# A change to a kernel

A Trainium2 kernel in raw Bass. Each change is traced through the code before it is run; then its result is given, and at the end why.

## The inputs

From the reference program:

~~~python
kernel_name = 'mk_xattn_seq_d1_seqx_r8_bf12a1'
~~~

The reference program's inputs, by name, type and shape:

~~~text
x: float32 [32, 128, 128]
ctx_1024: float32 [32, 120, 128]
L0_xattn_sa_wq: float32 [128, 128]
L0_xattn_sa_bq: float32 [128]
L0_xattn_sa_wk: float32 [128, 128]
L0_xattn_sa_bk: float32 [128]
L0_xattn_sa_wv: float32 [128, 128]
L0_xattn_sa_bv: float32 [128]
L0_xattn_sa_wo: float32 [128, 128]
L0_xattn_sa_bo: float32 [128]
L0_xattn_ca_wq: float32 [128, 128]
L0_xattn_ca_bq: float32 [128]
L0_xattn_ca_wk: float32 [128, 128]
L0_xattn_ca_bk: float32 [128]
L0_xattn_ca_wv: float32 [128, 128]
L0_xattn_ca_bv: float32 [128]
L0_xattn_ca_wo: float32 [128, 128]
L0_xattn_ca_bo: float32 [128]
L0_xattn_ln1_g: float32 [128]
L0_xattn_ln1_b: float32 [128]
L0_xattn_ln2_g: float32 [128]
L0_xattn_ln2_b: float32 [128]
L0_xattn_ln3_g: float32 [128]
L0_xattn_ln3_b: float32 [128]
L0_xattn_router_w: float32 [128, 8]
L0_xattn_router_b: float32 [8]
L0_xattn_e_w1: float32 [8, 128, 512]
L0_xattn_e_b1: float32 [8, 512]
L0_xattn_e_w2: float32 [8, 512, 128]
L0_xattn_e_b2: float32 [8, 128]
~~~

## The kernel

This version passes the check below. Parts that the changes do not touch are left out, as marked.

~~~python
import concourse.bass as bass
from concourse import mybir
from contextlib import ExitStack
fp32 = mybir.dt.float32
bf16 = mybir.dt.bfloat16
ALU = mybir.AluOpType
ACT = mybir.ActivationFunctionType
AX = mybir.AxisListType
B, SQ, SK, D, H = 32, 128, 120, 128, 16
HD = D // H
GB = 4
G = B // GB
# ... lines 13 to 21 left out
MASKED = -1e30
SELF, CROSS = 0, 1
KEYS = (SQ, SK)
E_, FF, TOPK = 8, 512, 2
FC = FF // 128
TOK = B * SQ
NTILE = TOK // 128
BLK = 256
RS = TOK + BLK
NULL_ROW = E_ * RS
ROW = D + 1
BLOCKS = TOPK * TOK // BLK + E_ - 1
# ... lines 34 to 41 stand in the diff
    return (CROSS, g - 1) if kind == SELF else (SELF, g + 2)
def exists(g):
    return not isinstance(g, int) or 0 <= g < G
def last_before(kind, g):
    for _ in range(4):
        kind, g = before(kind, g)
        if exists(g):
            return kind, g
    return None
def two_batches_ago(kind, g, b):
    if b >= 2:
        return kind, g, b - 2
    p = last_before(kind, g)
    return None if p is None else (*p, b + 2)
def wait(engine, sem, value):
    if not isinstance(value, int) or value > 0:
        engine.wait_ge(sem, value)
def wait_apart(engine, sem, value, passed):
    if isinstance(value, int):
# ... lines 61 to 63 left out
class Router:
    def __init__(self, nc, sb, slot, sem, name, first, last, x2_all, weights, tables, rows_dram, counts_before, stage,
                 turn_bank, logit_cols, within_cols, total_cols, after=None):
        self.nc, self.first, self.tiles, self.groups = nc, first, last - first, (last - first) // GB
        self.x2, self.weights, self.tables, self.rows_dram = x2_all, weights, tables, rows_dram
        self.counts_before, self.stage, self.turn_bank = counts_before, stage, turn_bank
# ... lines 70 to 72 left out
        self.w8 = {w: sb(f"{name}_{w}", [128, n, E_]) for w in (
# ... lines 74 to 76 left out
        self.chosen = sb(f"{name}_chosen", [128, n, E_], bf16)
        self.ahead = [sb(f"{name}_ahead{i}", [128, n, E_]) for i in range(2)]
        self.slot_f = sb(f"{name}_slot_f", [128, TOPK, n])
        self.slot = slot
        self.sems = after.sems if after else {w: sem(f"route_{w}") for w in self.ENDS}
        self.base = dict.fromkeys(self.ENDS, 0)
        if after:
            for w, end in after.ENDS.items():
                self.base[w] = after.links if w == "step_done" else end * (after.groups if w in self.PER_GROUP else 1)
        self.links = 0
    ENDS = {"step_done": 0, "turned": 1, "copied": 1, "logits_done": 1, "shift_done": 1, "exped": 1, "chosen_done": 1, "gap_done": 1,
            "gap_exped": 1, "counted": 1, "slot_done": 1, "staged": TOPK, "ids_done": TOPK, "scattered": 16 * TOPK * GB, "counts_read": 1}
    PER_GROUP = ("turned", "copied", "logits_done", "staged", "scattered")
    def await_(self, engine, name, value):
# ... lines 91 to 97 stand in the diff
    def logits(self, q):
        pe = self.nc.tensor
        self.await_(pe, "copied", q + 1)
        for j in range(GB):
            at = (GB * q + j) * E_
            mm = pe.matmul(self.logit_cols[:, at:at + E_], self.x2_t[q % 2][:, j * 128:(j + 1) * 128], self.tables["rw"][:], start=True, stop=True)
        mm.then_inc(self.sems["logits_done"], 1)
    def counts(self):
        pe = self.nc.tensor
        self.await_(pe, "chosen_done", 1)
        picks = self.chosen[:].rearrange("p j e -> p (j e)")
        pe.matmul(self.total_cols, self.tables["ones_b"][:], picks, start=True, stop=True)
        pe.matmul(self.within_cols, self.tables["earlier"][:], picks, start=True, stop=True).then_inc(self.sems["counted"], 1)
    def copy_turned(self, q):
        act = self.nc.scalar
        self.await_(act, "turned", q + 1)
        self.await_(act, "logits_done", q - 1)
        act.activation(self.x2_t[q % 2][:], self.turn_bank[q % 2][:], ACT.Copy).then_inc(self.sems["copied"], 1)
    def exp_logits(self):
        act = self.nc.scalar
        self.await_(act, "shift_done", 1)
        act.activation(self.w8["expo"][:], self.w8["shifted_logit"][:], ACT.Exp).then_inc(self.sems["exped"], 1)
    def exp_gap(self):
        act = self.nc.scalar
        self.await_(act, "gap_done", 1)
        act.activation(self.w1["egap"][:], self.w1["gap"][:], ACT.Exp).then_inc(self.sems["gap_exped"], 1)
    def copy_rows(self, q, k):
        at = slice(GB * q, GB * (q + 1))
        self.nc.scalar.activation(self.stage[k][:, at, 0:D], self.x2[:, self.first + GB * q:self.first + GB * (q + 1), :],
                                  ACT.Copy).then_inc(self.sems["staged"], 1)
    def link(self, op):
        self.links += 1
        op.then_inc(self.sems["step_done"], 1)
        self.await_(self.nc.vector, "step_done", self.links)
    def rep(self, ap):
        return ap.unsqueeze(2).to_broadcast([128, self.tiles, E_])
    def rows(self, ap):
        return ap.unsqueeze(1).to_broadcast([128, self.tiles, E_])
    def shift_logits(self):
        v, w8, w1, link = self.nc.vector, self.w8, self.w1, self.link
        self.await_(v, "logits_done", self.groups)
        link(v.tensor_tensor(w8["logit"][:], self.logit_cols.rearrange("p (j e) -> p j e", e=E_), self.rows(self.tables["rb_rows"][:]), ALU.add))
        link(v.tensor_reduce(w1["top"][:], w8["logit"][:], AX.X, ALU.max))
        v.tensor_tensor(w8["shifted_logit"][:], w8["logit"][:], self.rep(w1["top"][:]), ALU.subtract).then_inc(self.sems["shift_done"], 1)
    def choose_best(self):
        v, w8, w1, link, rep = self.nc.vector, self.w8, self.w1, self.link, self.rep
        self.await_(v, "exped", 1)
# ... lines 145 to 162 left out
    def places(self, counts):
        v, w8, link, n, ahead = self.nc.vector, self.w8, self.link, self.tiles, self.ahead
        self.await_(v, "counted", 1)
        totals = self.total_cols.rearrange("p (j e) -> p j e", e=E_)
        if self.counts_before is None:
            v.memset(ahead[0][:, 0], 0.0)
        else:
            v.tensor_copy(ahead[0][:, 0], self.counts_before[:])
        v.tensor_copy(w8["within"][:], self.within_cols.rearrange("p (j e) -> p j e", e=E_))
        link(v.tensor_copy(ahead[0][:, 1:n], totals[:, 0:n - 1]))
        span, now = 1, 0
        while span < n:
            v.tensor_copy(ahead[1 - now][:, 0:span], ahead[now][:, 0:span])
            link(v.tensor_tensor(ahead[1 - now][:, span:n], ahead[now][:, span:n], ahead[now][:, 0:n - span], ALU.add))
            span, now = 2 * span, 1 - now
        v.tensor_tensor(counts[:], ahead[now][:, n - 1], totals[:, n - 1], ALU.add).then_inc(self.sems["counts_read"], 1)
        link(v.tensor_tensor(w8["pos"][:], w8["within"][:], ahead[now][:], ALU.add))
        link(v.tensor_tensor(w8["within"][:], w8["pos"][:], self.rows(self.tables["region"][:]), ALU.add))
        v.tensor_tensor(w8["pos"][:], w8["within"][:], w8["one_a"][:], ALU.mult)
        link(v.tensor_tensor(w8["pick_b"][:], w8["within"][:], w8["one_b"][:], ALU.mult))
        v.tensor_reduce(self.slot_f[:, 0], w8["pos"][:], AX.X, ALU.add)
        link(v.tensor_reduce(self.slot_f[:, 1], w8["pick_b"][:], AX.X, ALU.add))
        v.tensor_copy(self.slot[:], self.slot_f[:]).then_inc(self.sems["slot_done"], 1)
    def weigh(self):
        v, w1, at = self.nc.vector, self.w1, slice(self.first, self.first + self.tiles)
        self.await_(v, "gap_exped", 1)
        self.link(v.tensor_scalar(w1["den"][:], w1["egap"][:], 1.0, None, ALU.add))
        self.link(v.reciprocal(self.weights[:, 0, at], w1["den"][:]))
        v.tensor_tensor(self.weights[:, 1, at], w1["egap"][:], self.weights[:, 0, at], ALU.mult)
# ... lines 192 to 195 left out
    def scatter(self, tiles):
        pool = self.nc.gpsimd
        self.await_(pool, "ids_done", TOPK)
        self.await_(pool, "staged", TOPK * self.groups)
        self.await_(pool, "slot_done", 1)
        for j in tiles:
            for k in range(TOPK):
                pool.indirect_dma_start(self.rows_dram, bass.IndirectOffsetOnAxis(ap=self.slot[:, k, j:j + 1], axis=0),
                                        self.stage[k][:, j, :], None).then_inc(self.sems["scattered"], 16)
def attention(nc, ctx, t, x2_all, banks, weights, tables, rows_dram, counts_early, q_diag_self, second_rows, early_slot, keep_sem):
    sb = lambda n, s, d=fp32: ctx.enter_context(nc.sbuf_tensor(n, s, d))
    both = lambda n, s, d=fp32: [sb(f"{n}_self", s, d), sb(f"{n}_cross", s, d)]
    sem = lambda n: ctx.enter_context(nc.semaphore(n))
    sems = lambda n: [sem(f"{n}_self"), sem(f"{n}_cross")]
    wq, wk, wv, wo = (both(n, [D, D]) for n in ("wq", "wk", "wv", "wo"))
# ... lines 211 to 222 left out
    src_t = [sb("src_t_self", [D, GB * SQ]), sb("src_t_cross", [D, GB * SK])]
# ... lines 224 to 238 left out
    stats = both("stats", [SQ, GB, 6])
    mean_var = both("mean_var", [SQ, GB, 2])
    var_eps = both("var_eps", [SQ, GB])
    rstd = both("rstd", [SQ, GB])
    z = both("z", [SQ, GB, D])
    zg = both("zg", [SQ, GB, D])
    t_bank, n_bank, o_bank, (m0, m1) = banks[0:2], banks[2:4], banks[4:6], banks[6:8]
    VALUES, SUMS, ROWS_OUT = slice(0, 128), slice(128, 256), slice(256, 384)
    q_dram = [nc.dram_tensor(f"q_dram{k}", (D, SLOTS, NT), bf16, kind="Internal").ap() for k in (SELF, CROSS)]
    k_dram = [nc.dram_tensor(f"k_dram{k}", (D, SLOTS, GB * KEYS[k]), bf16, kind="Internal").ap() for k in (SELF, CROSS)]
    passed = sem("passed")
# ... lines 250 to 256 stand in the diff
    first_in, early_in, late_in = sem("first_in"), sem("early_in"), sem("late_in")
    consts = sem("consts")
    const_step = sem("const_step")
    ident_zero, ident_done, earlier_set = sem("ident_zero"), sem("ident_done"), sem("earlier_set")
    x_in = sems("x_in")
    src_done, src_copied = sems("src_done"), sems("src_copied")
    k_done, q_done, v_done = sems("k_done"), sems("q_done"), sems("v_done")
    k_first, q_first = sems("k_first"), sems("q_first")
    k_rest, q_rest = sems("k_rest"), sems("q_rest")
    k_split, q_split = sems("k_split"), sems("q_split")
    k_last, q_last = sems("k_last"), sems("q_last")
    k_stored, q_stored = sems("k_stored"), sems("q_stored")
    packed = [[sem(f"packed_{k}_{h}") for h in range(2)] for k in ("self", "cross")]
    v_copied = sems("v_copied")
# ... lines 271 to 273 left out
    m_turned, m_copied = sems("m_turned"), sems("m_copied")
    shifted = [[sem(f"shifted_{k}_{h}") for h in range(2)] for k in ("self", "cross")]
    t_done, exp_done = sems("t_done"), sems("exp_done")
# ... lines 277 to 286 left out
    def stages(engine, stage):
        stage(SELF, -1)
        engine.wait_ge(early_in, EARLY_LOADS)
        stage(CROSS, -2)
        stage(SELF, 0)
        engine.wait_ge(late_in, LATE_LOADS)
        stage(CROSS, -1)
        stage(SELF, 1)
        stage(CROSS, 0)
        with engine.Fori(2, G - 1) as it:
            stage(SELF, it)
            stage(CROSS, it - 1)
        for it in (G - 1, G):
            stage(SELF, it)
            stage(CROSS, it - 1)
        stage(SELF, G + 1)
# ... lines 303 to 307 left out
    for k, p in ((SELF, "sa"), (CROSS, "ca")):
        into = early_loads if k == SELF else late_loads
        for w, tile in (("wv", wv), ("wo", wo)):
# ... lines 311 to 315 left out
    for w, tile in (("wk", wk), ("wq", wq)):
        late_loads.append((tile[CROSS][:], t[f"L0_xattn_ca_{w}"]))
    for w, tile in (("bq", bq), ("bk", bk)):
        late_loads.append((tile[CROSS][:], t[f"L0_xattn_ca_{w}"].rearrange("(p a) -> p a", a=1)))
# ... lines 320 to 326 left out
    def _(sp):
# ... lines 328 to 330 left out
        def shift_rows(kind, g, half):
            cols = slice(half * HB * SQ, (half + 1) * HB * SQ)
            wait(sp, m_copied[kind], 2 * g + half + 1)
# ... lines 334 to 337 left out
        def stage(kind, g):
            nk, ng = behind(kind, g)
            if isinstance(g, int) and (kind, g) == (SELF, -1):
# ... lines 341 to 346 left out
            if exists(g + 1):
                store(kind, g + 1, KEY, 0, k_first, slice(0, 3))
                store(kind, g + 1, QUERY, 0, q_first, slice(0, 4, 3))
                store(kind, g + 1, QUERY, 0, q_first, slice(5, 6))
                store(kind, g + 1, KEY, 1, k_split, slice(3, 5))
            if exists(ng):
                shift_rows(nk, ng, 0)
# ... lines 354 to 358 left out
            if isinstance(g, int) and (kind, g) == (SELF, -1):
                for dst, src in late_loads:
                    sp.dma_start(dst, src).then_inc(late_in, 16)
        def load_rows(kind, n):
# ... lines 363 to 365 left out
            else:
                wait(sp, src_done[CROSS], n)
# ... lines 368 to 370 left out
        def store(kind, n, what, part, ready, slots):
            parts, dram, stored = what
            wait(sp, ready[kind], n + 1)
            cols = GB * KEYS[kind] if what is KEY else NT
# ... lines 375 to 377 left out
        def load_packed(kind, n):
            g = n - 1
            if isinstance(n, int) and n == 0:
                sp.wait_ge(consts, CONSTS)
            for half in range(2):
                wait_apart(sp, t_done[kind], 16 * g + 8 * (half + 1), passed)
                qc = slice(half * HB * SQ, (half + 1) * HB * SQ)
                kc = slice(half * HB * KEYS[kind], (half + 1) * HB * KEYS[kind])
# ... lines 386 to 393 left out
        for kind in (SELF, CROSS):
            sp.wait_ge(k_stored[kind], 16 * 3 * G)
            sp.wait_ge(q_stored[kind], 16 * 4 * G)
    @block.tensor
    def _(pe):
        pe.wait_ge(first_in, FIRST_LOADS)
        pe.wait_ge(ident_done, 1)
        def turn_shift(kind, g, half, clear):
            clear()
            wait_apart(pe, m_split[kind], 2 * g + half + 1, passed)
            for b in range(half * HB, (half + 1) * HB):
                out = m1[0:SHIFT * H, :].bitcast(bf16)[:, b * SQ:(b + 1) * SQ]
                last = nc.tensor.transpose(out, max_parts[kind][:, b].rearrange("p c r a -> p (c r a)"), ident_b[:])
            last.then_inc(m_turned[kind], 1)
        def stage(kind, g):
            nk, ng = behind(kind, g)
            pk, pg = before(kind, g)
            main = exists(g)
            def m1_clear(use):
                k_, g_, at = kind, g, use
                for _ in range(24):
# ... lines 415 to 418 left out
                    if at == 0 and exists(g_):
                        return wait(pe, m_copied[k_], 2 * g_ + 2)
                    if at == 1 and k_ == CROSS and exists(before(k_, g_)[1]):
# ... lines 422 to 425 left out
                    if at == 3 and exists(behind(k_, g_)[1]):
                        k2, g2 = behind(k_, g_)
                        return wait(pe, m_copied[k2], 2 * g2 + 1)
            for b in range(GB):
                nat = (kind, g, GB - 1) if b == 0 else (nk, ng, b - 1)
                nat_before = (kind, g, GB - 2) if b == 0 else (kind, g, GB - 1) if b == 1 else (nk, ng, b - 2)
                last = (kind, g, b - 1) if b >= 1 else (pk, pg, GB - 1)
                for u in range(NU):
                    if main:
                        if b % HB == 0 and u == 0:
                            wait(pe, shifted[kind][b // HB], 32 * (g + 1))
                        if u >= 2:
                            wait(pe, exp_done[kind], 16 * g + 4 * b + u - 1)
                        elif b >= 1:
                            wait(pe, exp_done[kind], 16 * g + 4 * (b - 1) + u + 3)
                        elif (p := last_before(kind, g)) is not None:
                            wait(pe, exp_done[p[0]], 16 * p[1] + 12 + u + 3)
                        for i in range(2):
                            a = 2 * u + i
                            mm = nc.tensor.matmul(
                                t_bank[u % 2][0:KEYS[kind], i * 256:(i + 1) * 256].rearrange("p (c q) -> p c q", c=2),
                                k_pack[kind][:, a, b * KEYS[kind]:(b + 1) * KEYS[kind]],
                                q_diag[kind][:, a, :, b * SQ:(b + 1) * SQ], start=True, stop=True)
                        mm.then_inc(t_done[kind], 1)
                    if exists(nat[1]):
# ... lines 451 to 456 left out
                            wait(pe, max_done[k_], 16 * g_ + 4 * (b_ - 1) + u + 3)
                        else:
                            p = (kind, g) if exists(g) else last_before(kind, g)
                            if p is not None:
                                wait(pe, max_done[p[0]], 16 * p[1] + 12 + u + 3)
                        bank, keys = n_bank[u % 2], KEYS[k_]
                        if k_ == SELF:
                            nc.tensor.matmul(bank[:], ident_b[:], mask[:].rearrange("p h k -> p (h k)"), start=True, stop=False)
                        for i in range(4):
                            mm = nc.tensor.matmul(bank[:, i * keys:(i + 1) * keys],
                                                  q_diag[k_][0:ROWS, 2 * u + i // 2, i % 2, b_ * SQ:(b_ + 1) * SQ],
                                                  k_pack[k_][0:ROWS, 2 * u + i // 2, b_ * keys:(b_ + 1) * keys],
# ... lines 469 to 474 stand in the diff
                        turn_shift(nk, ng, 0, lambda: m1_clear(3))
                    if u in (1, 2) and exists(last[1]):
                        k_, g_, b_ = last
                        keys = KEYS[k_]
                        if u == 1:
                            if k_ == SELF:
                                wait(pe, select_done, 16 * g_ + 4 * b_ + 4)
                            else:
                                wait(pe, exp_done[k_], 16 * g_ + 4 * b_ + 4)
                            if b_ == 0:
                                wait(pe, v_copied[k_], g_ + 1)
                            if (w := two_batches_ago(*last)) is not None:
                                wait(pe, sum_done[w[0]], 4 * w[1] + w[2] + 1)
                        for c in range(4):
                            for j in range(4):
                                lhs = (v_wide[k_][0:keys, b_, j, 32 * c:32 * c + 32] if u == 1
                                       else head_ones[0:keys, 32 * c:32 * c + 32])
                                mm = nc.tensor.matmul(o_bank[b_ % 2][32 * j:32 * j + 32, VALUES if u == 1 else SUMS], lhs,
                                                      probs[0:keys, b_ % 2, 4 * j + c], start=c == 0, stop=c == 3)
                        if u == 2:
                            mm.then_inc(pvs_done[k_], 1)
                    if u == 1 and exists(ago[1]):
                        k_, g_, b_ = ago
# ... lines 498 to 511 stand in the diff
                        if exists(ng):
                            wait(pe, v_copied[nk], ng + 1)
                        for j in range(GB):
                            mm = nc.tensor.transpose(m0[:, j * keys:(j + 1) * keys], xin[kind][:, j, :], ident[0:keys, 0:keys])
                        mm.then_inc(src_done[kind], 1)
                    if (b, u) == (2, 1) and kind == CROSS and exists(pg):
                        wait(pe, z_done[SELF], pg + 1)
                        m1_clear(1)
                        for j in range(GB):
                            mm = nc.tensor.transpose(m1[:, j * SQ:(j + 1) * SQ], z[SELF][:, j, :], ident[:])
                        mm.then_inc(z_turned, 1)
                    if (b, u) == (2, 2) and exists(g + 1):
                        KT = GB * KEYS[kind]
                        wait(pe, src_copied[kind], g + 2)
                        m1_clear(2)
                        nc.tensor.matmul(m1[:, 0:KT], wk[kind][:], src_t[kind][:, 0:KT], start=True, stop=True).then_inc(k_done[kind], 1)
                    if (b, u) == (2, 3) and exists(g + 1):
                        if kind == CROSS:
# ... lines 530 to 546 stand in the diff
        act.wait_ge(first_in, FIRST_LOADS)
        def copy_shift(kind, g, half):
            cols = slice(half * HB * SQ, (half + 1) * HB * SQ)
            wait(act, m_turned[kind], 2 * g + half + 1)
            nc.scalar.activation(max_t[kind][0:SHIFT * H, cols], m1[0:SHIFT * H, :].bitcast(bf16)[:, cols], ACT.Copy).then_inc(m_copied[kind], 1)
        def stage(kind, g):
            nk, ng = behind(kind, g)
            pk, pg = before(kind, g)
            keys = KEYS[kind]
            for b in range(GB):
                for u in range(NU):
                    if exists(g):
                        if u == 0 and (w := two_batches_ago(kind, g, b)) is not None:
                            wait(act, pvs_done[w[0]], 4 * w[1] + w[2] + 1)
                        wait(act, t_done[kind], 16 * g + 4 * b + u + 1)
                        nc.scalar.activation(probs[0:keys, b % 2, 4 * u:4 * u + 4].rearrange("p h q -> p (h q)"),
                                             t_bank[u % 2][0:keys, :], ACT.Exp, scale=SCORE_SCALE).then_inc(exp_done[kind], 1)
                    if (b, u) == (1, 1) and exists(g):
                        copy_shift(kind, g, 1)
                    if (b, u) == (3, 1) and exists(ng):
                        copy_shift(nk, ng, 0)
                    if (b, u) == (1, 3) and exists(g + 1):
                        wait(act, src_done[kind], g + 2)
                        nc.scalar.activation(src_t[kind][:], m0[:, 0:GB * keys], ACT.Copy).then_inc(src_copied[kind], 1)
                    if (b, u) == (2, 1) and kind == CROSS and exists(pg):
                        wait(act, z_turned, pg + 1)
                        nc.scalar.activation(x1_t[:], m1[:], ACT.Identity, bias=ln_b_col[:], scale=ln_g_col[:]).then_inc(x1_copied, 1)
                    if (b, u) == (2, 2) and exists(g + 1):
                        wait(act, k_done[kind], g + 2)
                        wait(act, k_stored[kind], 16 * 3 * (g + 1))
                        nc.scalar.activation(k_parts[kind][:, 0, 0:GB * keys], m1[:, 0:GB * keys], ACT.Identity,
                                             bias=bk[kind][:]).then_inc(k_first[kind], 1)
                    if (b, u) == (2, 3) and exists(g + 1):
                        wait(act, q_done[kind], g + 2)
                        wait(act, q_stored[kind], 16 * 4 * (g + 1))
                        nc.scalar.activation(q_parts[kind][:, 0, :], m0[:], ACT.Identity, bias=bq[kind][:]).then_inc(q_first[kind], 1)
                    if (b, u) == (3, 0) and exists(g + 1):
                        wait(act, k_rest[kind], g + 2)
                        nc.scalar.activation(k_parts[kind][:, 1, 0:GB * keys], k_res[:, 0:GB * keys], ACT.Copy).then_inc(k_split[kind], 1)
# ... lines 586 to 601 stand in the diff
        nc.vector.memset(q_diag[SELF][:].rearrange("p a c t -> p (a c t)").bitcast(fp32), 0.0).then_inc(consts, 1)
        for kind in (SELF, CROSS):
            nc.vector.memset(k_pack[kind][96:128].rearrange("p a t -> p (a t)"), 1.0).then_inc(consts, 1)
        dve.wait_ge(first_in, FIRST_LOADS)
        def split_shift(kind, g, half):
            hb = slice(half * HB, (half + 1) * HB)
            top = row_max[kind][:, hb].rearrange("p b (a c) -> p b c a", c=2)
            rest = max_rest[:].rearrange("p b (a c) -> p b c a", c=2)
            parts = [max_parts[kind][:, hb, :, r] for r in range(SHIFT)]
            wait(dve, max_done[kind], 16 * g + 8 * (half + 1))
            nc.vector.tensor_copy(parts[0], top).then_inc(m_part[kind], 1)
            wait(dve, m_part[kind], 3 * (2 * g + half) + 1)
# ... lines 614 to 618 left out
        def stage(kind, g):
            nk, ng = behind(kind, g)
            pk, pg = before(kind, g)
            for b in range(GB):
                nat = (kind, g, GB - 1) if b == 0 else (nk, ng, b - 1)
                last = (kind, g, b - 1) if b >= 1 else (pk, pg, GB - 1)
                ago = (kind, g, b - 2) if b >= 2 else (pk, pg, b + 2)
                for u in range(NU):
                    if exists(nat[1]):
                        k_, g_, b_ = nat
                        keys = KEYS[k_]
                        wait(dve, nat_done[k_], 16 * g_ + 4 * b_ + u + 1)
                        nc.vector.tensor_reduce(row_max[k_][:, b_, 4 * u:4 * u + 4],
                                                n_bank[u % 2][:, 0:4 * keys].rearrange("p (h k) -> p h k", h=4),
# ... lines 633 to 646 left out
                    if (b, u) == (1, 1) and exists(ng):
                        keys = KEYS[nk]
                        wait(dve, v_done[nk], ng + 1)
                        for j in range(GB):
                            out = v_wide[nk][0:keys, j].rearrange("p j (c r) -> p j c r", r=40)[:, :, :, 0:HD]
                            op = nc.vector.tensor_tensor(out, m0[0:keys, j * D:(j + 1) * D].rearrange("p (j c i) -> p j c i", j=4, i=HD),
                                                         bv_rows[nk][0:keys].rearrange("p (j c i) -> p j c i", j=4, i=HD), ALU.add)
                        op.then_inc(v_copied[nk], 1)
                    if (b, u) == (0, 3) and exists(g):
                        split_shift(kind, g, 1)
                    if (b, u) == (2, 3) and exists(ng):
                        split_shift(nk, ng, 0)
                    if (b, u) == (2, 3) and exists(g + 1):
                        KT = GB * KEYS[kind]
                        wait(dve, k_first[kind], g + 2)
                        nc.vector.scalar_tensor_tensor(k_res[:, 0:KT], m1[:, 0:KT], bk[kind][:], k_parts[kind][:, 0, 0:KT], ALU.add,
# ... lines 663 to 665 left out
                        wait(dve, pvs_done[k_], 4 * g_ + b_ + 1)
                        nc.vector.reciprocal(recip[:, b_ % 2], o_bank[b_ % 2][:, SUMS]).then_inc(recip_done[k_], 1)
                        wait(dve, recip_done[k_], 4 * g_ + b_ + 1)
                        nc.vector.tensor_tensor(heads_t[:, b_ % 2], o_bank[b_ % 2][:, VALUES], recip[:, b_ % 2],
                                                ALU.mult).then_inc(heads_done[k_], 1)
                    if (b, u) == (2, 0) and exists(pg):
                        wait(dve, rstd_done[pk], pg + 1)
                        for j in range(GB):
                            op = nc.vector.tensor_scalar(z[pk][:, j], summed[pk][:, j], mean_var[pk][:, j, 0:1], rstd[pk][:, j:j + 1],
                                                         ALU.subtract, ALU.mult)
                        op.then_inc(z_done[pk], 1)
                    if (b, u) == (3, 0) and exists(g + 1):
# ... lines 678 to 693 stand in the diff
        nc.gpsimd.memset(ident[:], 0.0).then_inc(ident_zero, 1)
        pool.wait_ge(ident_zero, 1)
        nc.gpsimd.affine_select(out=ident[:], in_=ident[:], compare_op=ALU.not_equal, fill=1.0, base=0,
                                pattern=[[-1, 128]], channel_multiplier=1).then_inc(ident_done, 1)
        nc.gpsimd.memset(mask[:].rearrange("p h k -> p (h k)"), 0.0).then_inc(const_step, 1)
        nc.gpsimd.memset(head_ones[:], 0.0).then_inc(const_step, 1)
        nc.gpsimd.memset(minus_half[:], -0.5)
        for kind in (SELF, CROSS):
            nc.gpsimd.memset(v_wide[kind][:].rearrange("p b j c -> p (b j c)"), 0.0).then_inc(consts, 1)
        pool.wait_ge(const_step, 2)
        nc.gpsimd.affine_select(out=mask[:], in_=mask[:], compare_op=ALU.is_ge, fill=MASKED, base=0,
                                pattern=[[0, 4], [-1, SQ]], channel_multiplier=1).then_inc(consts, 1)
# ... lines 706 to 713 left out
        nc.gpsimd.iota(tables["first_weight"][:], [[-1, E_]], base=E_, channel_multiplier=0,
                       allow_small_or_imprecise_dtypes=True).then_inc(consts, 1)
        nc.gpsimd.iota(tables["region"][:], [[RS, E_]], base=0, channel_multiplier=0,
                       allow_small_or_imprecise_dtypes=True).then_inc(consts, 1)
        nc.gpsimd.memset(q_diag[CROSS][:].rearrange("p a c t -> p (a c t)").bitcast(fp32), 0.0).then_inc(consts, 1)
        def rows(tile):
            return tile[:].unsqueeze(1).to_broadcast([128, GB, D])
        def second_result(g):
            wait_apart(pool, z_done[CROSS], g + 1, passed)
            wait_apart(pool, x2_done, g, passed)
            nc.gpsimd.tensor_tensor(zg[CROSS][:], z[CROSS][:], rows(ln_g_rows[CROSS]), ALU.mult).then_inc(zg_done[CROSS], 1)
            wait_apart(pool, zg_done[CROSS], g + 1, passed)
            nc.gpsimd.tensor_tensor(x2_all[:, bass.ds(g * GB, GB), :], zg[CROSS][:], rows(ln_b_rows[CROSS]), ALU.add).then_inc(x2_done, 1)
        def stage(kind, g):
            nk, ng = behind(kind, g)
            pk, pg = before(kind, g)
            for b in range(GB):
                for u in range(NU):
                    if kind == SELF and exists(g):
                        wait_apart(pool, exp_done[SELF], 16 * g + 4 * b + u + 1, passed)
# ... lines 734 to 745 left out
                    if (b, u) == (0, 0) and isinstance(g, int) and (kind, g) == (CROSS, -1):
                        nc.gpsimd.tensor_tensor(res_rows[:], ln_b_rows[SELF][:], bo_rows[CROSS][:], ALU.add).then_inc(const_step, 1)
                        pool.wait_ge(const_step, 3)
                    if (b, u) == (0, 0) and kind == CROSS and exists(g):
                        wait_apart(pool, z_done[SELF], g + 1, passed)
                        wait_apart(pool, sum_done[CROSS], 4 * g, passed)
                        wait_apart(pool, resid_done[CROSS], g, passed)
                        nc.gpsimd.tensor_tensor(zg[SELF][:], z[SELF][:], rows(ln_g_rows[SELF]), ALU.mult).then_inc(zg_done[SELF], 1)
                        wait_apart(pool, zg_done[SELF], g + 1, passed)
                        nc.gpsimd.tensor_tensor(resid[CROSS][:], zg[SELF][:], rows(res_rows), ALU.add).then_inc(resid_done[CROSS], 1)
                    if kind == CROSS and (b, u) == (1, 0) and exists(g - 1):
                        second_result(g - 1)
                    if kind == SELF and (b, u) == (2, 1) and isinstance(pg, int) and pg == G - 1:
                        second_result(pg)
                    for at, parts, rest, split_done, last_done, cols in (
                            ((3, 0), k_parts, k_res, k_split, k_last, GB * KEYS[kind]),
                            ((3, 1), q_parts, q_res, q_split, q_last, NT)):
                        if (b, u) == at and exists(g + 1):
# ... lines 764 to 776 stand in the diff
    sb = lambda n, s, d=fp32: ctx.enter_context(nc.sbuf_tensor(n, s, d))
    sem = lambda n: ctx.enter_context(nc.semaphore(n))
    i32 = mybir.dt.int32
    w2, b1, b2, moe_in = shared
    block_expert, block_row = counts_tab
    region = tables["region"]
    pad = sb("pad", [128, PADS, BLK // 128, ROW])
    LATE_TILES = NTILE - EARLY_TILES
    NG = LATE_TILES * E_
    router = Router(nc, sb, sb("late_slot", [128, TOPK, LATE_TILES], i32), sem, "late", EARLY_TILES, NTILE, x2_all, weights, tables, rows_dram, counts_early,
                    [sb(f"rb_rows{k}", [128, LATE_TILES, ROW])[:] for k in range(TOPK)],
                    banks[0:2], banks[2][:, 0:NG], banks[3][:, 0:NG], banks[3][:, NG:2 * NG], early)
    count_all = sb("r_count", [128, E_])
    step, consts, tri_set = sem("r_step"), sem("r_consts"), sem("r_tri_set")
    padded, last_count, count_done = sem("r_padded"), sem("r_last_count"), sem("r_count_done")
    jt = sb("r_jt", [1, 16]); nb3 = sb("r_nb3", [1, E_, 16]); nb = sb("r_nb", [1, E_])
    tri = sb("r_tri", [1, E_, E_]); end3 = sb("r_end3", [1, E_, E_]); end = sb("r_end", [1, E_]); start = sb("r_start", [1, E_])
    jb = sb("r_jb", [1, BLOCKS, E_]); past = sb("r_past", [1, BLOCKS, E_]); reached = sb("r_reached", [1, BLOCKS, E_])
    inside = sb("r_inside", [1, BLOCKS, E_]); base8 = sb("r_base8", [1, E_]); at8 = sb("r_at8", [1, BLOCKS, E_]); at8b = sb("r_at8b", [1, BLOCKS, E_])
# ... lines 796 to 798 left out
    pad_at = sb("r_pad_at", [1, E_]); pad_row = sb("r_pad_row", [1, E_], i32)
    CONSTS = 5
    with nc.Block() as block:
        @block.sync
        def _(sp):
# ... lines 804 to 808 left out
            sp.dma_start(rows_dram[NULL_ROW:NULL_ROW + SPARE * BLK].rearrange("(a p) r -> p a r", p=128),
                         pad[:, E_:PADS].rearrange("p n a r -> p (n a) r")).then_inc(padded, 16)
            sp.wait_ge(last_count, 1)
            for e in range(E_):
                at = sp.value_load(pad_row[0:1, e:e + 1], min_val=0, max_val=NULL_ROW - BLK)
                sp.dma_start(rows_dram[bass.ds(at, BLK)].rearrange("(a p) r -> p a r", p=128), pad[:, e]).then_inc(padded, 16)
            sp.wait_ge(padded, 16 * (E_ + 1))
        @block.gpsimd
        def _(pool):
            router.row_ids()
# ... lines 819 to 821 left out
            nc.gpsimd.affine_select(out=tri[:], in_=tri[:], compare_op=ALU.is_ge, fill=0.0, base=0,
                                    pattern=[[1, E_], [-1, E_]], channel_multiplier=0).then_inc(consts, 1)
            nc.gpsimd.iota(jb[:], [[1, BLOCKS], [0, E_]], base=0, channel_multiplier=0, allow_small_or_imprecise_dtypes=True).then_inc(consts, 1)
            nc.gpsimd.iota(pad[:, :, :, D:ROW].bitcast(i32), [[BLK, PADS], [128, BLK // 128], [0, 1]], base=TRASH,
                           channel_multiplier=1).then_inc(consts, 1)
            early.scatter(range(EARLY_SCATTERED, EARLY_TILES))
            router.scatter(range(LATE_TILES))
            router.await_(pool, "scattered", 16 * TOPK * LATE_TILES)
        @block.tensor
        def _(pe):
            for g in range(LATE_TILES // GB):
                router.turn(g)
                if g:
                    router.logits(g - 1)
            router.logits(LATE_TILES // GB - 1)
            router.counts()
        @block.scalar
        def _(act):
            for g in range(LATE_TILES // GB):
                router.copy_turned(g)
            for g in range(LATE_TILES // GB):
                router.copy_rows(g, 0)
            router.exp_logits()
            for g in range(LATE_TILES // GB):
                router.copy_rows(g, 1)
            router.exp_gap()
        @block.vector
        def _(dve):
# ... lines 850 to 856 left out
            router.shift_logits()
            router.choose_best()
            router.choose_second()
            router.places(count_all)
            router.weigh()
            dve.wait_ge(consts, CONSTS)
            router.await_(dve, "counts_read", 1)
# ... lines 864 to 866 left out
            link(v.tensor_tensor(nb3[:], count.unsqueeze(2).to_broadcast([1, E_, 16]), jt[:].unsqueeze(1).to_broadcast([1, E_, 16]), ALU.is_gt))
            link(v.tensor_reduce(nb[:], nb3[:], AX.X, ALU.add))
            link(v.tensor_tensor(end3[:], tri[:], nb[:].unsqueeze(1).to_broadcast([1, E_, E_]), ALU.mult))
            link(v.tensor_reduce(end[:], end3[:], AX.X, ALU.add))
            link(v.tensor_tensor(start[:], end[:], nb[:], ALU.subtract))
            many = lambda ap: ap.unsqueeze(1).to_broadcast([1, BLOCKS, E_])
# ... lines 873 to 882 left out
            link(v.scalar_tensor_tensor(spare[:], jb[:, :, 0], end[:, E_ - 1:E_], used0[:], ALU.subtract, ALU.mult))
# ... lines 884 to 886 left out
            link(v.tensor_scalar(bexp2[:], bexp[:], float(E_ - 1), None, ALU.min))
            v.tensor_copy(block_row[:], brow3[:])
            link(v.tensor_copy(block_expert[:], bexp2[:]))
def experts(nc, ctx, t, x2_all, weights, counts_tab, rows_dram, out, banks, shared, tables):
    sb = lambda n, s, d=fp32: ctx.enter_context(nc.sbuf_tensor(n, s, d))
    sem = lambda n: ctx.enter_context(nc.semaphore(n))
# ... lines 893 to 923 left out
    def is_last(n, r):
        return isinstance(n, int) and 4 * n + r == LAST
    def expert_of(engine, j):
        return engine.value_load(block_expert[0:1, bass.ds(j, 1)], min_val=0, max_val=E_ - 1)
    with nc.Block() as block:
# ... lines 929 to 941 left out
        def _(pe):
            pe.wait_ge(moe_in, 48)
            def turn(n, r):
                j, i = 4 * n + r, r % 2
                pe.wait_ge(x_in[i], 16 * (2 * n + r // 2 + 1))
                wait(pe, x_copied, j - 1)
                for a in range(NT2):
                    mm = nc.tensor.transpose(xb[i][:, a * 128:(a + 1) * 128], xr[i][:, a, 0:D], ident[:])
                mm.then_inc(x_turned, 1)
# ... lines 951 to 959 left out
            def down(n, r):
# ... lines 961 to 964 left out
                for a in range(NT2):
                    for c in range(FC):
                        mm = nc.tensor.matmul(yb[i][:, a * D:(a + 1) * D], hid[i][:, c, a * 128:(a + 1) * 128],
                                              w2[:, bass.ds(e, 1), c, :].rearrange("p a d -> p (a d)"), start=c == 0, stop=c == FC - 1)
                mm.then_inc(down_done, 1)
            def body(n, r):
                if not is_last(n, r):
                    if not is_last(*follower(n, r)):
                        turn(*follower(*follower(n, r)))
                    up(*follower(n, r))
                down(n, r)
            turn(0, 0)
            turn(0, 1)
# ... lines 978 to 1028 left out
    assert G % BUFS == 0
    with ExitStack() as c2:
        sb = lambda n, s, d=fp32: c2.enter_context(nc.sbuf_tensor(n, s, d))
        sem = lambda n: c2.enter_context(nc.semaphore(n))
        y = [sb(f"f_y{g}", [128, TOPK, GB, D]) for g in range(G)]
# ... lines 1034 to 1044 left out
        with nc.Block() as block:
            @block.sync
            def _(sp):
                for g in range(G):
# ... lines 1049 to 1055 left out
                for g in range(G):
                    sp.wait_ge(o_done, g + 1)
                    sp.dma_start(out_v[g], outt[g % BUFS][:]).then_inc(stored[g % BUFS], 16)
                for i in range(BUFS):
                    sp.wait_ge(stored[i], 16 * G // BUFS)
            @block.vector
            def _(dve):
# ... lines 1063 to 1066 left out
                for g in range(G):
# ... lines 1068 to 1086 left out
                offset(G - 1)
            @block.scalar
            def _(act):
                for g in range(G):
# ... lines 1091 to 1097 left out
            def _(pool):
# ... lines 1099 to 1109 left out
                for g in range(G):
                    i = g % BUFS
                    if g + 1 < G:
# ... lines 1113 to 1118 left out
def decoder_layer(nc, t, out):
    with ExitStack() as ctx:
        banks = [ctx.enter_context(nc.psum_tensor(f"bank{i}", [128, 512], fp32)) for i in range(8)]
        x2_all = ctx.enter_context(nc.sbuf_tensor("x2_all", [128, NTILE, D], fp32))
        weights = ctx.enter_context(nc.sbuf_tensor("weights", [128, TOPK, NTILE], fp32))
        tables = [ctx.enter_context(nc.sbuf_tensor(n, [1, BLOCKS], mybir.dt.int32)) for n in ("block_expert", "block_row")]
        rows_dram = nc.dram_tensor("rows_dram", (NULL_ROW + SPARE * BLK, ROW), fp32, kind="Internal").ap()
        sb = lambda n, s, d=fp32: ctx.enter_context(nc.sbuf_tensor(n, s, d))
        constants = {"ident": sb("ident", [128, 128]), "rw": sb("rw", [D, E_]), "rb_rows": sb("rb_rows", [128, E_]),
                     "earlier": sb("earlier", [128, 128], bf16), "ones_b": sb("ones_b", [128, 128], bf16),
                     "first_weight": sb("first_weight", [128, E_]), "region": sb("region", [128, E_])}
        counts_early = sb("counts_early", [128, E_])
        q_diag_self = sb("q_diag_self", [128, NP, 2, NT], bf16)
        second_rows = sb("second_rows", [128, EARLY_TILES, ROW])
        early_slot = sb("early_slot", [128, TOPK, EARLY_TILES], mybir.dt.int32)
        sem = lambda n: ctx.enter_context(nc.semaphore(n))
        with ExitStack() as part:
            early = attention(nc, part, t, x2_all, banks, weights, constants, rows_dram, counts_early, q_diag_self,
                              second_rows, early_slot, sem)
        with ExitStack() as moe:
            sb = lambda n, s: moe.enter_context(nc.sbuf_tensor(n, s, fp32))
            shared = (sb("w2_all", [128, E_, FC, D]), sb("b1_all", [128, E_, FC]), sb("b2_all", [128, E_, D]),
                      moe.enter_context(nc.semaphore("moe_in")))
            with ExitStack() as part:
                routing(nc, part, t, x2_all, weights, tables, rows_dram, banks[0:4], shared, constants, counts_early, early)
# ... lines 1144 to 1160 left out
~~~

## The check

Each version is built for the chip and then run in the instruction-level simulator with its race detector on. The run must end, and the outputs must be finite and agree with the reference within bounds. A version can fail by a data race, a semaphore race, a deadlock, NaN or inf, wrong values, a read of memory that it has not written, or a refusal by the build. The simulator fills memory that was never written with NaN and refuses most reads of bytes that still belong to an earlier tile.

## Change 1, to the kernel above

~~~diff
--- before.py
+++ after.py
@@ -34,8 +34,8 @@
 SPARE = BLOCKS - TOPK * TOK // BLK
 TRASH = TOPK * TOK
 PADS = E_ + SPARE
-EARLY_SCATTERED = 14
-EARLY_TILES = (G - 2) * GB
+EARLY_SCATTERED = 15
+EARLY_TILES = (G - 3) * GB
 def before(kind, g):
     return (CROSS, g - 2) if kind == SELF else (SELF, g + 1)
 def behind(kind, g):
@@ -91,7 +91,7 @@
         wait(engine, self.sems[name], self.base[name] + value)
     def turn(self, q):
         pe, nc = self.nc.tensor, self.nc
-        self.await_(pe, "copied", q - 1)
+        self.await_(pe, "copied", q if self.turn_bank[0] is self.turn_bank[1] else q - 1)
         for j in range(GB):
             mm = pe.transpose(self.turn_bank[q % 2][:, j * 128:(j + 1) * 128], self.x2[:, self.first + GB * q + j, :], self.tables["ident"][:])
         mm.then_inc(self.sems["turned"], 1)
@@ -250,7 +250,7 @@
     idle = q_diag[SELF][:].rearrange("p a c t -> p (a c t)").bitcast(fp32)[:, 0:EARLY_TILES * ROW]
     router = Router(nc, sb, early_slot, keep_sem, "early", 0, EARLY_TILES, x2_all, weights, tables, rows_dram, None,
                     [idle.rearrange("p (j r) -> p j r", r=ROW), second_rows[:]],
-                    t_bank, m1[:, 256:256 + EARLY_TILES * E_], m0[:, 0:EARLY_TILES * E_], m0[:, 256:256 + EARLY_TILES * E_])
+                    [m0, m0], m1[:, 256:256 + EARLY_TILES * E_], m0[:, 0:EARLY_TILES * E_], m0[:, 256:256 + EARLY_TILES * E_])
     EARLY = EARLY_TILES // GB
     def unit_of(kind, g, b, u, *stage):
         return 4 * b + u if isinstance(g, int) and (kind, g) == stage else None
@@ -469,6 +469,16 @@
                                                   start=k_ == CROSS, stop=k_ == CROSS or i == 3)
                         mm.then_inc(nat_done[k_], 1)
                     ago = (kind, g, b - 2) if b >= 2 else (pk, pg, b + 2)
+                    if (b, u) == (1, 1) and exists(ng):
+                        keys = KEYS[nk]
+                        wait(pe, q_first[nk], ng + 1)
+                        wait(pe, q_rest[nk], ng + 1)
+                        if isinstance(g, int) and g == G:
+                            router.await_(pe, "counts_read", 1)
+                        for j in range(GB):
+                            mm = nc.tensor.matmul(m0[0:keys, j * D:(j + 1) * D], src_t[nk][:, j * keys:(j + 1) * keys],
+                                                  wv[nk][:], start=True, stop=True)
+                        mm.then_inc(v_done[nk], 1)
                     if (b, u) == (1, 1) and main:
                         turn_shift(kind, g, 1, lambda: m1_clear(0))
                     if (b, u) == (3, 1) and exists(ng):
@@ -498,14 +508,6 @@
                         wait(pe, heads_done[k_], 4 * g_ + b_ + 1)
                         nc.tensor.matmul(o_bank[b_ % 2][:, ROWS_OUT], heads_t[:, b_ % 2],
                                          wo[k_][:], start=True, stop=True).then_inc(y_done[k_], 1)
-                    if (b, u) == (1, 1) and exists(ng):
-                        keys = KEYS[nk]
-                        wait(pe, q_first[nk], ng + 1)
-                        wait(pe, q_rest[nk], ng + 1)
-                        for j in range(GB):
-                            mm = nc.tensor.matmul(m0[0:keys, j * D:(j + 1) * D], src_t[nk][:, j * keys:(j + 1) * keys],
-                                                  wv[nk][:], start=True, stop=True)
-                        mm.then_inc(v_done[nk], 1)
                     if (b, u) == (1, 3) and exists(g + 1):
                         keys = KEYS[kind]
                         wait(pe, x_in[kind], 16 * (g + 2))
@@ -530,17 +532,20 @@
                             wait(pe, x1_copied, g + 2)
                         nc.tensor.matmul(m0[:], wq[kind][:], (x1_t if kind == CROSS else src_t[SELF])[:], start=True,
                                          stop=True).then_inc(q_done[kind], 1)
-                    if (i := unit_of(kind, g, b, u, SELF, G)) is not None:
-                        if i == 0:
+                    if (i := unit_of(kind, g, b, u, SELF, G - 1)) is not None and i >= 6:
+                        if i == 6:
                             pe.wait_ge(x2_done, EARLY)
-                            pe.wait_ge(exp_done[CROSS], 16 * (G - 1))
-                        if i < EARLY:
-                            router.turn(i)
-                        if 1 <= i <= EARLY:
-                            router.logits(i - 1)
-                        if i == 11:
-                            pe.wait_ge(v_copied[CROSS], G)
-                            router.counts()
+                            pe.wait_ge(v_copied[CROSS], G - 1)
+                            pe.wait_ge(m_copied[SELF], 2 * G)
+                        if i % 2 == 0:
+                            router.turn(i // 2 - 3)
+                        else:
+                            if i == 15:
+                                pe.wait_ge(m_copied[CROSS], 2 * (G - 2) + 1)
+                            router.logits(i // 2 - 3)
+                    if (i := unit_of(kind, g, b, u, CROSS, G - 2)) == 14:
+                        pe.wait_ge(q_rest[CROSS], G)
+                        router.counts()
         stages(pe, stage)
     @block.scalar
     def _(act):
@@ -586,16 +591,16 @@
                     if (b, u) == (3, 1) and exists(g + 1):
                         wait(act, q_rest[kind], g + 2)
                         nc.scalar.activation(q_parts[kind][:, 1, :], q_res[:], ACT.Copy).then_inc(q_split[kind], 1)
-                    if (i := unit_of(kind, g, b, u, SELF, G)) is not None:
-                        if i < EARLY:
-                            router.copy_turned(i)
-                        if i == 7:
+                    if (i := unit_of(kind, g, b, u, SELF, G - 1)) is not None and i >= 6 and i % 2 == 0:
+                        router.copy_turned(i // 2 - 3)
+                    if (i := unit_of(kind, g, b, u, CROSS, G - 2)) is not None:
+                        if i == 0:
                             router.exp_logits()
-                        if i == 11:
+                        if i == 10:
                             router.exp_gap()
-                        if 8 <= i < 8 + EARLY:
+                        if 4 <= i < 4 + EARLY:
                             for k in range(TOPK):
-                                router.copy_rows(i - 8, k)
+                                router.copy_rows(i - 4, k)
         stages(act, stage)
     @block.vector
     def _(dve):
@@ -678,16 +683,16 @@
                         wait(dve, q_first[kind], g + 2)
                         nc.vector.scalar_tensor_tensor(q_res[:], m0[:], bq[kind][:], q_parts[kind][:, 0, :], ALU.add,
                                                        ALU.subtract).then_inc(q_rest[kind], 1)
-                    if (i := unit_of(kind, g, b, u, SELF, G)) is not None:
-                        if i == 7:
+                    if (i := unit_of(kind, g, b, u, CROSS, G - 2)) is not None:
+                        if i == 0:
                             router.shift_logits()
-                        if i == 8:
+                        if i == 2:
                             router.choose_best()
-                        if i == 10:
+                        if i == 6:
                             router.choose_second()
-                        if i == 12:
-                            router.places(counts_early)
-                            router.weigh()
+                    if unit_of(kind, g, b, u, SELF, G) == 0:
+                        router.places(counts_early)
+                        router.weigh()
         stages(dve, stage)
     @block.gpsimd
     def _(pool):
@@ -764,13 +769,12 @@
                             wait_apart(pool, split_done[kind], g + 2, passed)
                             nc.gpsimd.tensor_tensor(parts[kind][:, 2, 0:cols], rest[:, 0:cols], parts[kind][:, 1, 0:cols],
                                                     ALU.subtract).then_inc(last_done[kind], 1)
-                    if (i := unit_of(kind, g, b, u, SELF, G)) == 0:
+                    if unit_of(kind, g, b, u, CROSS, G - 2) == 1:
                         router.row_ids()
-                    if (i := unit_of(kind, g, b, u, CROSS, G - 1)) is not None and 1 <= i <= 10:
-                        router.scatter([i - 1])
-                    if (i := unit_of(kind, g, b, u, SELF, G + 1)) is not None:
-                        if i < 4:
-                            router.scatter([EARLY_SCATTERED - 4 + i])
+                    if (i := unit_of(kind, g, b, u, SELF, G)) is not None and i < 6:
+                        router.scatter([i])
+                    if (i := unit_of(kind, g, b, u, CROSS, G - 1)) is not None and 1 <= i < 1 + EARLY_SCATTERED - 6:
+                        router.scatter([5 + i])
         stages(pool, stage)
     return router
 def routing(nc, ctx, t, x2_all, weights, counts_tab, rows_dram, banks, shared, tables, counts_early, early):
~~~

### Trace

1. The hunks, in order.
 - Constants: `EARLY_SCATTERED` 14→15, and `EARLY_TILES` 24→20 (G = 8). `EARLY` becomes 5, `LATE_TILES` 12, `NG` 96.
 - `turn`: waits for `copied` ≥ q when both turn banks are one.
 - Early router: turn bank moves from `t_bank` to `[m0, m0]`. Logits stay in m1 columns 256:416, counts in m0 0:160 and 256:416.
 - PE: the v matmul at (1,1) moves ahead of `turn_shift` and gains a `counts_read` wait.
 - PE router: moves to stage (SELF,7), i = 6..15; counts go to (CROSS,6), i = 14.
 - ACT: `copy_turned` at (SELF,7), even i ≥ 6; exps and `copy_rows` in (CROSS,6).
 - DVE: choice in (CROSS,6); `places` and `weigh` at (SELF,8) unit 0.
 - Pool: `row_ids` at (CROSS,6) unit 1; scatters in (SELF,8) and (CROSS,7).

2. Tile counts. (SELF,8) units 0..5 scatter tiles 0..5. (CROSS,7) units 1..9 scatter 6..14. Routing's `early.scatter(range(15, 20))` does the rest, so all 20 are covered once. The late base for `scattered` is 128·5 = 640 = 20·32. The late `staged` base is 2·5 = 10. Both agree with what the early part increments. Three late groups times four tiles give 12.

3. Is x2 ready? At i = 6 PE does `pe.wait_ge(x2_done, EARLY)`, that is 5. Pool runs `second_result(g - 1)` at (CROSS,g) (1,0), so group 4 is made in (CROSS,5), before (SELF,7). Tiles 0..19 are exactly groups 0..4.

4. m0 as the turn bank. In (SELF,7), g+1 = 8 does not exist, so there is no source turn and no q matmul. The v matmul for (CROSS,6) at i = 5 writes m0, and DVE reads it. PE waits `v_copied[CROSS]` ≥ 7 at i = 6, which is that read.
 turn(0) is at i = 6, logits(0) at i = 7, turn(1) at i = 8, up to turn(4) at 14 and logits(4) at 15. turn(q) waits `copied` ≥ q, so ACT has read the preceding turn before it is overwritten. logits(4) waits `copied` ≥ 5, so m0 is free when (CROSS,6) (1,3) turns its source.

5. Counts in m0. (CROSS,6) runs q(7) into m0 at (2,3). ACT reads it for `q_first`, then DVE at (3,0) for `q_rest`, its eighth increment. PE's `pe.wait_ge(q_rest[CROSS], G)` asks for 8, so both readers are past. DVE reads counts in `places` at (SELF,8) unit 0. The next m0 write is the v matmul for (CROSS,7) at (SELF,8) (1,1), which waits `counts_read`. Closed.

6. Can the new order deadlock? ACT in (CROSS,6) unit 0 waits `shift_done`, and DVE's `shift_logits` in unit 0 needs only logits issued in (SELF,7). DVE's `choose_best` at unit 2 needs ACT's unit 0. `exp_gap` at unit 10 follows `choose_second` at 6, and PE's counts at 14 follow that. In (SELF,7), PE's i = 15 waits on ACT's i = 13, which needs PE's i = 13. No cycle appears in the printed lines.

7. Is the idle q_diag[SELF] still being read when it is filled? `copy_rows` starts at (CROSS,6) unit 4. ACT waited `t_done[SELF]` ≥ 128 at (SELF,7) i = 15, the last t matmul reading it, and the nat reads for batch 3 were earlier in b = 0. Pool's `row_ids` follows its wait for `exp_done[SELF]` ≥ 128, which follows the same event. The body of `row_ids` is left out. Staged totals 10, as scatter asks.

8. m1 in (SELF,7). Logits write m1 256:416; `turn_shift` writes m1[0:48] in fp32 columns 0:128 (half 0) or 128:256 (half 1), and ACT's `copy_shift` reads them. The bytes are disjoint but the bank is one. The Trainium skill's PSUM page says a TensorE write and a ScalarE read of one bank and 32-partition quadrant collide even at disjoint columns.
 For half 1 of (SELF,7), at i = 5, PE waits `m_copied[SELF]` ≥ 16 at i = 6. That closes logits(0), (1) and (2).

9. What of half 0 of (CROSS,6)? `behind(SELF, 7)` is (CROSS,6), so at (3,1), i = 13, PE executes `turn_shift(nk, ng, 0, ...)`, which increments `m_turned[CROSS]` to 13. Later in the same unit comes the router block: i = 13 is odd, i // 2 - 3 = 3, so `router.logits(3)` writes m1[:, 352:384].
 The wait `m_copied[CROSS]` ≥ 13 stands under `if i == 15`, so it guards logits(4) only.

10. Does another wait order logits(3) after ACT's read? logits(3) waits `copied` ≥ 4, from `copy_turned(3)` on ACT at i = 12, before the `copy_shift` at i = 13. Between `turn_shift` and logits(3), PE does the value matmuls, waiting `select_done` for batch 2 and `sum_done`, then the output matmul, waiting `heads_done` for batch 1. None follows ACT's `copy_shift(CROSS, 6, 0)`. In the other direction, ACT's read waits only `m_turned`, raised before logits(3). So a PE write on all 128 partitions of m1 and an ACT read of partitions 0..47 have no order.
 The window is real: ACT's copy follows its exp of unit 13, while PE is 17 matmuls from logits(3).

11. Later m1 readers. DVE's `shift_logits` in (CROSS,6) unit 0 waits `logits_done` 5, after the i = 15 wait, so it does not meet ACT's copy. PE's next m1 write, at (1,1), waits on DVE's `split_shift` at (0,3), which follows the linked logit read. Closed.

12. Weighing. Counts, m0, staging, scatters and wait order hold. The one open pair is logits(3) against `copy_shift` in bank m1 at (SELF,7) i = 13. It touches disjoint columns, so a detector that compares bytes alone would let it through and values would stay right; one that tracks banks reports it. The forecast is a PSUM bank conflict, with doubt only about whether the check sees it.

Verdict before the run: it fails with a data race (chance of passing: 36 in 100).

### Result

The version failed with a data race.

~~~text
PsumBankConflict: PSUM bank conflict (core 0): PE WRITE(bank7) and the earlier Activation READ(bank7) both use PSUM bank 7, partitions 0-31, and nothing orders them: the earlier instruction is Activation instruction #337 and engine PE is only synchronized with Activation instructions through #335.
Prior Instruction I-3599 : ACT Activation wait:S[m_turned_cross]>=13 out=[dt.bfloat16@max_t_cross_set:[[512, 48], [1, 256]]] in=[dt.bfloat16@bank7_set:[[1024, 48], [1, 256]], 0, 1, 0] func=ActivationFunctionType.Copy  update:S[m_copied_cross]++1
Current Instruction I-2519 :  PE Matmult wait:S[route_copied]>=4 out=[dt.float32@bank7_set+352:[[512, 128], [1, 8]]] in=[dt.float32@rw_set:[[8, 128], [1, 8]], dt.float32@early_x2_t1_set:[[512, 128], [1, 128]]] start_tensor_calc=True stop_tensor_calc=True tile_size=(128, 128) tile_position=(0, 0) 
~~~

## Trying a fix

Steps 9 and 10 found this fault: `router.logits(3)` writes bank 7 (m1) columns 352:360 after `route_copied` 4, unordered with Activation's 48-partition read behind `m_turned_cross` 13. A repair can make the guard of `m_copied[CROSS]` ≥ 13 precede logits(3), at i = 13; queue order then covers logits(4).

~~~diff
--- before.py
+++ after.py
@@ -541,5 +541,5 @@
                             router.turn(i // 2 - 3)
                         else:
-                            if i == 15:
+                            if i == 13:
                                 pe.wait_ge(m_copied[CROSS], 2 * (G - 2) + 1)
                             router.logits(i // 2 - 3)
~~~

The wait for 13 now precedes both logits(3) and logits(4), while logits(0) to logits(2) precede the turn itself in PE's queue. It cannot close a cycle: ACT's `copy_shift` needs only the unit 13 scores and the turn, both issued earlier by PE. The printed uses of m0, the counts and the staging bank hold; the remaining risk is a second fault, hidden by the first, in later stages or left-out lines. Chance of passing: 87 in 100.

The patched version passed the check.

The passing run confirms the guard at i = 13 under the simulator; it was not run on a chip. The patch cures the fault and gives up only the possible overlap of ACT's copy with `logits(3)` and with the PE work queued behind it, up to the old wait at i = 15. Correction: "columns 352:360" fits only the first of four matmuls, since `for j in range(GB):` makes `logits(3)` write 352:384. The printed lines show no other place to mend; for the lines left out, only the passing run speaks.

## Why change 1 failed

The PSUM page of the Trainium skill gives the deciding rule: two engines in one bank and 32-partition quadrant need an order, even at disjoint columns. Before the change, the logits ran at i = 1 to 6 of (SELF, 8), behind `exp_done[CROSS]` ≥ 112, and the next half-0 shift came at i = 13. On a chip, overlapping accesses would raise `PSUM_COLLISION` and mostly return wrong read data.

The trace in hindsight. The forecast was right, and by the real cause. Steps 9 and 10 decided it and hold: the guard covers only `logits(4)`, and `copied` ≥ 4 is raised before the `copy_shift` at i = 13. Step 7 leaned on `row_ids`, whose body is left out, as it says. The result settles the doubt in step 12: the check tracks banks, so disjoint columns do not excuse the pair. The pass of the patched version agrees with steps 2 to 7 and 11 as far as the simulator checks them.

To carry over. When matmuls that share a PSUM bank and 32-partition quadrant with another engine's reads or writes move to other units, list each such access in the new window and check that waits, with queue order, put it before or after each of those matmuls, disjoint columns included.
